# A change to a kernel

A Trainium2 kernel in raw Bass. Each change is traced through the code before it is run; then its result is given, and at the end why.

## The inputs

From the reference program:

~~~python
kernel_name = 'mk_seq_preln_d1_jaxref_r4_335a24'
~~~

The reference program's inputs, by name, type and shape:

~~~text
L0_attn_x: float32 [8, 1024, 256]
L0_attn_ln_g: float32 [256]
L0_attn_ln_b: float32 [256]
L0_attn_W_in: float32 [1024, 256]
L0_attn_conv_w: float32 [512, 4]
L0_attn_conv_b: float32 [512]
L0_attn_W_xp: float32 [48, 512]
L0_attn_W_dt: float32 [512, 16]
L0_attn_b_dt: float32 [512]
L0_attn_A_log: float32 [512, 16]
L0_attn_D: float32 [512]
L0_attn_W_out: float32 [256, 512]
L0_ffn_router_w: float32 [256, 8]
L0_ffn_router_b: float32 [8]
L0_ffn_we_gate: float32 [8, 256, 256]
L0_ffn_we_up: float32 [8, 256, 256]
L0_ffn_we_down: float32 [8, 256, 256]
~~~

## The kernel

This version passes the check below. Parts that the changes do not touch are left out, as marked.

~~~python
from contextlib import ExitStack
import numpy as np
import concourse.bass as bass
from concourse import mybir
F32 = mybir.dt.float32
U32 = mybir.dt.uint32
ALU = mybir.AluOpType
ACT = mybir.ActivationFunctionType
AX_X = mybir.AxisListType.X
P = 128
BATCH, SEQ, DM = 8, 1024, 256
DI, NS, TAPS, RANK = 512, 16, 4, 16
NE = 8
T = 512
NQ = BATCH * SEQ // T
QT = T // P
DC = DM // P
CC = DI // P
R = 4
G = NS // R
J = P // 32
UN = CC * G
EPS = 1e-5
CAP = NQ * T + P
ZERO_PAGE = NE * CAP
ROWS = ZERO_PAGE + P
RW = DM + 2
NOWHERE = 4.0 * NQ * T
LAST = 3 * NE - 2
NTH = 16
FIRST = -UN - 7
SCATTER = 8
LG, PL, WT = 2, 13, 3
NX, NY = 7, 2
# ... lines 35 to 40 stand in the diff
        self.ready = UN * (q + 1)
        self.nk = LAST if q == NQ - 1 else 2 * QT if q > 0 else 1
        self.tiles = before.tiles + before.nk if before else 0
        rows = [(k, t) for k in range(2) for t in range(QT)]
        a_slot = 2 if q >= NQ - 2 else 2
        self.scatter = {row: self.ready + SCATTER + n // a_slot for n, row in enumerate(rows)}
        self.swap = self.scatter[0, QT - 1]
        if q == NQ - 1:
            first = max(self.ready + TAIL_AT, before.at[-1] + 1)
            self.at = [first + k for k in range(self.nk)]
        elif q == NQ - 2:
# ... lines 52 to 89 left out
         3): ["D2"], (-1, 4): ["E2"], (0, 4): ["L2"], (1, 3): ["D3", "E3"], (2, 2): ["L3"], (17, 2): ["O0"],
         (18, 1): ["O1"], (20, 2): ["F0"], (20, 3): ["F1"], (21, 3): ["R0"], (24, 0): ["K0"]}
def listed(table, first, s, place):
    return [(q, k) for q in range(NQ) for k in (table if q > 0 else first).get((s - UN * q, place), [])]
def pieces(s, at, first):
# ... lines 95 to 100 stand in the diff
    return listed(TAKES, TAKES0, s, place)
TURNED, DOWN = [], []
for s in range(FIRST, TOTAL_SLOTS):
    for _ in tiles_in(s - 3, False):
        DOWN.append((s, len(TURNED)))
    for _ in tiles_in(s, False):
        TURNED.append((s, len(DOWN)))
RESULTS_BEFORE = [sum(d[0] < s for d in DOWN) for s, _ in TURNED]
TOKENS_BEFORE = [n for _, n in DOWN]
TOKENS_WITH = [sum(t[0] <= s for t in TURNED) for s, _ in DOWN]
LATE = len(TURNED)
RING = [item for s in range(FIRST, TOTAL_SLOTS) for place in range(5) for item in made_in(s, place)]
MADE = {item: k + 1 for k, item in enumerate(RING)}
TAKEN = {item: k + 1 for k, item in enumerate(RING)}
FIVE = sum(q == 0 and name[0] in "XUWPZ" or name == "D0" and q == 0 for q, name in RING)
# ... lines 116 to 124 left out
def mamba_moe(nc, x, w_in, w_xp, w_dt, w_out, w_moe, chan, a_log, ln_gb, r_w, r_b, consts, out):
    with ExitStack() as ctx:
        def sb(name, shape, dt=F32):
            return ctx.enter_context(nc.sbuf_tensor(name, shape, dt))
        def ps(name, shape):
            return ctx.enter_context(nc.psum_tensor(name, shape, F32))
        def sem(name):
            return ctx.enter_context(nc.semaphore(name))
# ... lines 133 to 140 left out
        d_conv = lies(2048, CC, TAPS, P)
# ... lines 142 to 147 left out
        REPS = 9222
        rep_all = lies(REPS, 2, 2, J * T)
        rep_dt = rep_all[:, :, 0].rearrange("p b (j t) -> p b j t", t=T)
        rep_dtu = rep_all[:, :, 1].rearrange("p b (j t) -> p b j t", t=T)
        hs = lies(REPS + 4 * J * T, 3, J, T)
        w_xp_s = sb("w_xp_s", [P, CC, RANK + 2 * NS])
        w_out_s = sb("w_out_s", [P, CC, DM])
        chan_s = sb("chan_s", [P, CC, TAPS + 3])
        a_s = sb("a_s", [P, UN, J])
# ... lines 157 to 162 left out
        before = const_s[:, P + 32:2 * P + 32]
        ones = const_s[:, 2 * P + 32 + NE:2 * P + 33 + NE].to_broadcast([P, P])
# ... lines 165 to 177 left out
        d_skip = sb("d_skip", [P, CC, P])
# ... lines 179 to 185 left out
        rst = sb("rst", [P, 2, QT, 13])
        halo = sb("halo", [P, CC, TAPS - 1])
        uc = sb("uc", [P, 2, CC, T])
        sz = sb("sz", [P, 2, CC, T])
        t_s = sb("t_s", [P, T])
# ... lines 191 to 196 stand in the diff
        ix = sb("ix", [P, QT, 8], U32)
        gap = sb("gap", [P, QT, 2])
        wv = sb("wv", [P, 2, QT])
        hot = sb("hot", [P, 2, QT, NE])
        r5 = sb("r5", [P, QT + 2, NE])
# ... lines 202 to 225 left out
        dA = ps("dA", [P, J, T])
# ... lines 227 to 230 left out
        bc_d = nc.dram_tensor("bc_d", (2 * NS, T), F32, kind="Internal").ap()
        dt_d = nc.dram_tensor("dt_d", (2, 2, CC, P, T), F32, kind="Internal").ap()
        sorted_x = nc.dram_tensor("sorted_x", (ROWS, RW), F32, kind="Internal").ap()
        s_w = sem("s_w")
        s_w2 = sem("s_w2")
        s_init = sem("s_init")
        s_diag = sem("s_diag")
        s_a = sem("s_a")
# ... lines 239 to 260 left out
        s_dtw = [sem(f"s_dtw{i}") for i in range(2)]
        s_b = [sem(f"s_brow{g}") for g in range(G)]
        s_c = [sem(f"s_crow{g}") for g in range(G)]
        s_rdt = [sem(f"s_rdt{i}") for i in range(2)]
        s_rdtu = [sem(f"s_rdtu{i}") for i in range(2)]
        s_exp = sem("s_exp")
# ... lines 267 to 277 stand in the diff
        s_x2w = sem("s_x2w")
        s_xf = sem("s_xf")
        s_lg = sem("s_lg")
        s_gap = sem("s_gap")
        s_ge = sem("s_ge")
# ... lines 283 to 286 left out
        s_past = sem("s_past")
        s_te = sem("s_te")
        s_sct = [[sem(f"s_sct{k}{i}") for i in range(2)] for k in range(2)]
        s_swap = sem("s_swap")
        s_xt = [sem(f"s_xt{i}") for i in range(NX)]
# ... lines 292 to 298 stand in the diff
        s_tg = sem("s_tg")
        s_td = sem("s_td")
        s_xv = sem("s_xv")
        s_yv = sem("s_yv")
        s_tanh = sem("s_tanh")
# ... lines 304 to 315 left out
        def wait(eng, s, value):
            if value > 0:
                eng.wait_ge(s, value)
# ... lines 319 to 328 left out
        def bank(q, name):
            k = BANK[q, name]
            return dA[:, k - 1, :] if k > 0 else ring[:, :]
        block = ctx.enter_context(nc.Block())
        @block.sync
        def _(sp):
            sp.dma_start(xs[:, 0], x_v[0]).then_inc(s_x[0], 16)
            skip = 2 * P + 32
            for dst, src in ((const_s[:, 0:skip], consts[:, 0:skip]), (const_s[:, skip:], consts[:, skip + P:]), (ln_s[:], ln_gb),
                             (chan_s[:], chan), (w_in_s[:], w_in)):
                sp.dma_start(dst, src).then_inc(s_w, 16)
            for dst, src in ((w_xp_s, w_xp), (w_dt_s, w_dt), (a_s, a_log), (w_out_s, w_out), (rw_s, r_w), (rb_s, r_b)):
                sp.dma_start(dst[:], src).then_inc(s_w2, 16)
# ... lines 342 to 346 left out
            def store_bc(q):
                wait(sp, s_ract, TAKEN[q, "P0"])
                for g in range(G):
                    wait(sp, s_b[g], 64 * q)
                    wait(sp, s_c[g], 64 * q)
                sp.dma_start(bc_d, xd[RANK:RANK + 2 * NS, :]).then_inc(s_bcw, 16)
            def load_b(q, g):
                wait(sp, s_bcw, 16 * q + 16)
                wait(sp, s_dbu, UN * q - G + g + 1)
                for r in range(R):
                    src = bc_d[R * g + r:R * g + r + 1, :].to_broadcast([32, T])
                    sp.dma_start(b_bc[32 * r:32 * r + 32, g, :], src).then_inc(s_b[g], 16)
# ... lines 359 to 374 stand in the diff
            def load_rep(q, c, part):
                used = G * (CC * q + c - 1)
                sp.wait_ge(s_dtw[c % 2], 32 * (2 * q + c // 2 + 1))
                wait(sp, s_exp, J * used)
# ... lines 379 to 386 stand in the diff
            def tile_row(eng, g, k):
                return eng.value_load(tb[0:1, g.b, k:k + 1], min_val=0, max_val=ZERO_PAGE)
            def load_tile(g, k):
                v = g.tiles + k
                if k == 0:
# ... lines 392 to 413 left out
            def no_tokens(e):
                sp.wait_ge(s_none, 2)
                if e < NE:
                    sp.wait_ge(s_pad, 1)
                    at = sp.value_load(te_pad[0:1, e:e + 1], min_val=0, max_val=ZERO_PAGE - T - P)
                    dst, n = sorted_x[bass.ds(at, T + P), :].rearrange("(k p) d -> p k d", p=P), (T + P) // P
                else:
                    dst, n = sorted_x[ZERO_PAGE:ROWS, :].rearrange("(k p) d -> p k d", p=P), 1
                sp.dma_start(dst, nothing.unsqueeze(1).to_broadcast([P, n, RW])).then_inc(s_zero, 16)
            def load_late(e):
                if e < 4:
                    sp.wait_ge(s_ring, max(MADE_ALL[NQ - 1, kind] for kind in "ZW"))
                elif e < 6:
                    sp.wait_ge(s_ring, MADE_ALL[NQ - 1, "D"])
                    sp.wait_ge(s_bcw, 16 * NQ)
                    for i in range(2):
                        sp.wait_ge(s_dtw[i], 64 * NQ)
                else:
# ... lines 432 to 438 stand in the diff
                front = 0 <= q + 1 < NQ
                for p, k in pieces(s, (-4, -1, 1, 6), (-10, -1, 3, 6)):
                    store_dt(p, k)
                if q >= 0 and front and n == 7 or s == -13:
                    store_bc(q + 1)
# ... lines 444 to 450 left out
                    load_tile(g, k)
                if q >= 0 and front and n >= 12:
                    load_b(q + 1, n - 12)
                if s == -12:
                    for g in range(G):
# ... lines 456 to 461 stand in the diff
                    load_rep(q + 1, 0, (0, 1))
                if 0 <= q < NQ and n - 1 in (0, 4, 8):
                    load_rep(q, (n - 1) // G + 1, (2, 3))
                if q >= 0 and front and n - 1 == 12 or s == -9:
                    load_rep(q + 1, 0, (2, 3))
                if n == 0 and 0 <= q < NQ:
                    load_c(q, G - 1)
                if front and n >= 13:
# ... lines 470 to 473 left out
                    for e, at in enumerate((11, 11, 12, 12, 13, 13, 14, 14, 15)):
                        if n == at:
                            no_tokens(e)
            sp.wait_ge(s_add, 16 * TILES)
            sp.wait_ge(s_x2w, 16 * NQ)
# ... lines 479 to 485 stand in the diff
                    last = pe.transpose(bank(q, f"X{c}")[:, i * P:(i + 1) * P], xn[:, i, c * P:(c + 1) * P], ident)
                last.then_inc(s_ring, 1)
            def in_proj(q, ch):
                name = f"U{ch}" if ch < CC else f"Z{ch - CC}"
                pe.wait_ge(s_ract, TAKEN_ALL[q, "X"])
# ... lines 491 to 500 left out
            def x_proj(q):
# ... lines 502 to 504 left out
                for c in range(CC):
                    last = pe.matmul(bank(q, "P0")[0:RANK + 2 * NS, :], w_xp_s[:, c, :], uc[:, q % 2, c, :], start=c == 0, stop=c == CC - 1)
# ... lines 507 to 510 left out
            def out_proj(q, a):
                pe.wait_ge(s_yg, CC * (q + 1))
                pe.wait_ge(s_xs, q + 1)
                for i in range(2 * a, 2 * a + 2):
                    for c in range(CC):
# ... lines 516 to 524 left out
            def router(q):
                pe.wait_ge(s_ract, TAKEN_ALL[q, "F"])
                pe.matmul(ring[:, 0:QT * NE].rearrange("p (i e) -> p i e", e=NE), const_s[0:1, 2 * P + 32 + NE:2 * P + 33 + NE].to_broadcast([1, P]),
                          rb_s[0:1, :].unsqueeze(1).to_broadcast([1, QT, NE]), start=True, stop=False, skip_group_check=True)
# ... lines 529 to 533 left out
            def ranks(q):
# ... lines 535 to 539 left out
                pe.matmul(rows[:, 0:n + 1], ident, r5[:, n:n + 1, :].to_broadcast([P, n + 1, NE]), start=True, stop=False, skip_group_check=True)
                pe.matmul(rows[:, n + 1:n + 2], ident, r5[:, n + 1:n + 2, :], start=False, stop=False, skip_group_check=True)
                for k in range(2):
                    pe.matmul(rows[:, 0:n], before, hot[:, k, 0:n, :], start=False, stop=False, skip_group_check=True)
                    for i in range(n):
                        later = n + 1 - i
                        last = pe.matmul(rows[:, i + 1:n + 2], ones, hot[:, k, i:i + 1, :].to_broadcast([P, later, NE]),
                                         start=False, stop=k == 1 and i == n - 1, skip_group_check=True)
                last.then_inc(s_ring, 1)
            def make(item):
# ... lines 550 to 557 left out
                if kind == "Z":
                    in_proj(q, CC + c)
# ... lines 560 to 567 left out
                if kind == "F":
                    transpose_xf(q, c)
                if kind == "R":
                    router(q)
                if kind == "K":
                    ranks(q)
# ... lines 574 to 586 stand in the diff
                last.then_inc(s_ymm, 1)
            def down(g, k):
                v = g.tiles + k
                pe.wait_ge(s_h, v + 1)
                pe.wait_ge(s_wdn[v % 2], by_parity(v))
                wait(pe, s_yv, v)
# ... lines 593 to 611 left out
                    for c in range(DC):
                        col = c * 2 * DM + f * P
                        last = pe.matmul(p_g[:, f, :], w_e[:, v % 2, col:col + P], xT[:, v % 2, c, :], start=c == 0, stop=c == DC - 1)
                last.then_inc(s_tg, 1)
            def late_transpose(g, k):
# ... lines 617 to 624 stand in the diff
                last.then_inc(s_ta, 1)
            expert = {}
            def late_gate_up(g, k):
                v = g.tiles + k
                pe.wait_ge(s_te, g.q + 1)
                e = expert[v] = pe.value_load(te[0:1, g.b, k:k + 1], min_val=0, max_val=NE - 1)
                pe.wait_ge(s_xv, v + 1)
                if v == LATE:
                    pe.wait_ge(s_yg, CC * NQ)
# ... lines 634 to 639 left out
            def late_turn(g, k):
# ... lines 641 to 643 left out
                for c in range(DC):
                    last = pe.transpose(dA[:, v % 2, c * P:(c + 1) * P], hT[:, v % 2, c, :], ident)
# ... lines 646 to 655 left out
            for s in range(FIRST, TOTAL_SLOTS):
# ... lines 657 to 664 left out
                if 0 < s <= UN * NQ:
                    weigh(s - 1)
# ... lines 667 to 677 left out
                    make(item)
                for item in made_in(s, 3):
                    make(item)
                for item in made_in(s, 4):
                    make(item)
# ... lines 683 to 695 stand in the diff
                act.activation(d_skip[:, c, :], ident, ACT.Copy, scale=chan_s[:, c, TAPS + 2:TAPS + 3]).then_inc(s_diag, 1)
            def totals(q):
                act.wait_ge(s_x[q % 3], 16 * (q // 3 + 1))
                wait(act, s_mean[0], q)
                for i in range(QT):
                    last = act.activation(xs[:, q % 3, i, :], xs[:, q % 3, i, :], ACT.Copy, accum_out=total[:, 0, i:i + 1])
                last.then_inc(s_tot, 1)
            def free(k, q):
# ... lines 704 to 708 left out
                elif q >= 2:
# ... lines 710 to 720 left out
            def norm_x(q):
                act.wait_ge(s_rs[0], q + 1)
                for i in range(QT):
                    last = act.activation(xn[:, i, :], xs[:, q % 3, i, :], ACT.Identity, scale=rst[:, 0, i, 5:6], bias=rst[:, 0, i, 7:8])
                last.then_inc(s_xn, 1)
                act.wait_ge(s_xn, q + 1)
                for i in range(QT):
                    last = act.activation(xs[:, q % 3, i, :], xs[:, q % 3, i, :], ACT.Identity, scale=rst[:, 0, i, 8:9], bias=rst[:, 0, i, 9:10])
                last.then_inc(s_xs, 1)
            def norm_x2(q):
                act.wait_ge(s_rs[1], q + 1)
                for i in range(QT):
                    last = act.activation(xf[:, q % 2, i, 0:DM], xs[:, q % 3, i, :], ACT.Identity, scale=rst[:, 1, i, 1:2], bias=rst[:, 1, i, 3:4])
                last.then_inc(s_xf, 1)
                act.wait_ge(s_tables, 5)
                act.activation(xf[:, q % 2, :, DM + 1].bitcast(U32), token[:, QT * q:QT * q + QT], ACT.Copy).then_inc(s_token, 1)
            def take_u(q, c):
                v = CC * q + c
                if v >= 2:
                    act.wait_ge(s_ring, MADE[(v - 2) // CC, f"W{(v - 2) % CC}"])
                head = zero3[:] if q % 2 == 0 else halo[:, c, :]
                act.activation(ubuf[:, c % 2, 0:TAPS - 1], head, ACT.Copy).then_inc(s_halo, 1)
                act.wait_ge(s_halo, v + 1)
                if q % 2 == 0:
                    act.activation(halo[:, c, :], bank(q, f"U{c}")[:, T - TAPS + 1:T], ACT.Copy)
                act.activation(ubuf[:, c % 2, TAPS - 1:], bank(q, f"U{c}"), ACT.Copy).then_inc(s_ract, 1)
            def take_conv(q, c):
                wait(act, s_yg, CC * (q - 2) + c + 1)
                act.activation(uc[:, q % 2, c, :], bank(q, f"W{c}"), ACT.Identity, bias=chan_s[:, c, TAPS:TAPS + 1]).then_inc(s_ract, 1)
            def take_z(q, c):
                if q >= 2:
                    act.wait_ge(s_ring, MADE_ALL[q - 2, "O"])
                act.activation(sz[:, q % 2, c, :], bank(q, f"Z{c}"), ACT.Copy).then_inc(s_ract, 1)
            def take_xd(q):
                wait(act, s_bcw, 16 * q)
                n = RANK + 2 * NS
                act.activation(xd[0:n, :], bank(q, "P0")[0:n, :], ACT.Copy).then_inc(s_ract, 1)
            def take_dt(q, c):
                wait(act, s_dtw[c % 2], 32 * (2 * q + c // 2))
                act.activation(dtub[:, c % 2, :], bank(q, f"D{c}"), ACT.Abs, bias=chan_s[:, c, TAPS + 1:TAPS + 2])
                act.activation(dtb[:, c % 2, :], bank(q, f"D{c}"), ACT.Relu, bias=chan_s[:, c, TAPS + 1:TAPS + 2]).then_inc(s_ract, 1)
            def exp_abs(q, c):
                v = CC * q + c
                act.wait_ge(s_ract, TAKEN[q, f"D{c}"])
                act.activation(dtub[:, c % 2, :], dtub[:, c % 2, :], ACT.Exp, scale=-1.0).then_inc(s_e, 1)
# ... lines 766 to 769 left out
                act.activation(t_s[:], t_s[:], ACT.Identity, bias=1.0, scale=-1.0).then_inc(s_s, 1)
            def log_one(q, c):
                act.wait_ge(s_t, CC * q + c + 1)
# ... lines 773 to 779 left out
            def take(item):
# ... lines 781 to 791 left out
                if kind == "X":
                    if q >= 1:
                        act.wait_ge(s_ring, MADE_ALL[q - 1, "Z"])
                    act.activation(xnT[:, c, :], bank(*item), ACT.Identity,
                                   scale=ln_s[:, 0, c:c + 1], bias=ln_s[:, 1, c:c + 1]).then_inc(s_ract, 1)
# ... lines 797 to 806 left out
                if kind == "O":
                    wait(act, s_mean[1], q)
                    for i in range(2):
                        last = act.activation(xs[:, q % 3, 2 * c + i, :], ring[:, i * DM:i * DM + DM], ACT.Copy,
                                              accum_out=total[:, 1, 2 * c + i:2 * c + i + 1])
                    last.then_inc(s_ract, 1)
                if kind == "F":
                    if q + 2 < NQ:
                        act.wait_ge(s_ring, MADE_ALL[q + 2, "X"])
                    act.activation(xfT[:, c, :], ring[:], ACT.Copy).then_inc(s_ract, 1)
                if kind == "R":
                    wait(act, s_lg, LG * q)
                    act.activation(lg[:], ring[:, 0:QT * NE].rearrange("p (i e) -> p i e", e=NE), ACT.Copy).then_inc(s_ract, 1)
                if kind == "K":
                    wait(act, s_state, q)
                    act.activation(r5[:], ring[:, 0:(QT + 2) * NE].rearrange("p (i e) -> p i e", e=NE), ACT.Copy).then_inc(s_ract, 1)
            def decay(u, j):
                q, n = u // UN, u % UN
                c = n // G
# ... lines 826 to 849 stand in the diff
            def second_weight(q):
                act.wait_ge(s_w12, WT * (q + 1))
                scattered_all(act, 0, q)
                act.activation(xf[:, q % 2, :, DM], wv[:, 1], ACT.Copy).then_inc(s_swap, 1)
            def take_xt(g, k):
# ... lines 855 to 857 left out
                src = dA[:, 2 + v % 2, 0:DM] if v >= LATE else p_a[:, 0:DM]
                act.activation(xT[:, v % 2], src.rearrange("p (c t) -> p c t", t=P), ACT.Copy).then_inc(s_xv, 1)
            def take_y(g, k):
# ... lines 861 to 865 left out
                act.activation(yt[:, v % NY, :], p_a[:, DM:2 * DM], ACT.Copy, scale=xt[:, v % NX, DM:DM + 1]).then_inc(s_yv, 1)
            def late_take(g, k):
# ... lines 868 to 870 left out
                act.activation(hT2[:, v % 2], dA[:, v % 2, 0:DM].rearrange("p (c t) -> p c t", t=P), ACT.Copy).then_inc(s_th, 1)
            def tanh(g, k):
# ... lines 873 to 875 left out
                act.activation(th[:, v % 2], gate(g, v), ACT.Tanh, scale=0.5).then_inc(s_tanh, 1)
            diagonals(0)
            for s in range(FIRST, TOTAL_SLOTS):
# ... lines 879 to 888 left out
                for p in ahead(s, 9, -19):
                    totals(p)
                if 0 <= s < UN * NQ and q % 2 == 0:
                    keep01(s)
                if n == 3 and 0 <= q - 1 < NQ:
# ... lines 894 to 899 stand in the diff
                    squares(0, p)
                if 0 <= s + 1 < UN * NQ:
                    decay(s + 1, 1)
                for item in taken_in(s, 1):
                    take(item)
                for item in taken_in(s, 2):
                    take(item)
# ... lines 907 to 928 stand in the diff
                    norm_x2(q - 1)
                if s in (FIRST + 3, FIRST + 4, FIRST + 5):
                    diagonals(s - FIRST - 2)
                if s == FIRST + 6:
                    decay_rates()
        @block.vector
        def _(dve):
            def tables():
                dve.wait_ge(s_w, 80)
                dve.tensor_reduce(lane[:, 0:1], before, AX_X, ALU.add).then_inc(s_tables, 1)
                dve.tensor_scalar(r5[:, QT, :], iota, float(CAP), None, ALU.mult).then_inc(s_tables, 1)
                dve.tensor_scalar(r5[:, QT + 1, :], iota, 0.0, None, ALU.mult).then_inc(s_tables, 1)
                dve.wait_ge(s_tables, 1)
                dve.tensor_scalar(lane[:, 1:2], lane[:, 0:1], -1.0, float(P - 1), ALU.mult, ALU.add).then_inc(s_tables, 1)
# ... lines 943 to 976 stand in the diff
                dve.tensor_tensor(sz[:, q % 2, c, :], yps[:], sz[:, q % 2, c, :], ALU.mult).then_inc(s_yg, 1)
            def route(q):
                count = [LG * q]
                def then(ins):
                    ins.then_inc(s_lg, 1)
                    count[0] += 1
                    dve.wait_ge(s_lg, count[0])
# ... lines 984 to 992 left out
                dve.tensor_tensor(hot[:], ix[:, :, 0:2].rearrange("p i k -> p k i").unsqueeze(3).to_broadcast([P, 2, QT, NE]),
                                  iota.unsqueeze(1).unsqueeze(1).to_broadcast([P, 2, QT, NE]), ALU.is_equal).then_inc(s_hot, 1)
            def weights(q):
                count = [WT * q]
                def then(ins):
                    ins.then_inc(s_w12, 1)
                    count[0] += 1
                    dve.wait_ge(s_w12, count[0])
# ... lines 1001 to 1003 left out
                then(dve.tensor_scalar(wv[:, 0], e, 1.0, 2.0, ALU.add, ALU.mult))
                then(dve.reciprocal(w0, wv[:, 0]))
                then(dve.tensor_tensor(wv[:, 1], w0, e, ALU.mult))
            def place(q):
                done = [PL * q]
                def step_of(ins):
                    ins.then_inc(s_place, 1)
                    done[0] += 1
                    return done[0]
# ... lines 1013 to 1019 stand in the diff
                                              rows_k[:, 0 if last else 1:NTH - 1 if last else NTH].unsqueeze(1).to_broadcast([P, NE, NTH - 1]),
                                              ALU.is_gt if last else ALU.is_ge))
                if q == NQ - 2:
                    dve.tensor_copy(te_pad[:], r5[:, QT, :]).then_inc(s_pad, 1)
                dve.wait_ge(s_place, a)
                a2 = step_of(dve.tensor_reduce(posf[:], row2[:], AX_X, ALU.add))
                dve.wait_ge(s_place, b)
                c = step_of(dve.tensor_reduce(count_e[:, 1:NE + 1], full[:, :, 1:NTH], AX_X, ALU.add))
# ... lines 1028 to 1031 left out
                e = step_of(dve.tensor_tensor_scan(upto[:], ones_e.to_broadcast([P, NE + 1]), count_e[:], 0.0, ALU.mult, ALU.add))
                dve.wait_ge(s_place, e)
                f = step_of(dve.tensor_tensor(past[:, 0:nk, 0:NE + 1], upto[:].unsqueeze(1).to_broadcast([P, nk, NE + 1]),
                                              iota_k[:, 0:nk].unsqueeze(2).to_broadcast([P, nk, NE + 1]), ALU.is_le))
                g5 = step_of(dve.scalar_tensor_tensor(base[:, 1:NE + 1], upto[:, 0:NE], -float(P), head[:], ALU.mult, ALU.add))
# ... lines 1037 to 1040 left out
                dve.tensor_reduce(tef[:, 0:nk], past[:, 0:nk, 1:NE], AX_X, ALU.add).then_inc(s_past, 1)
# ... lines 1042 to 1045 left out
                k = step_of(dve.tensor_tensor(past[:, 0:nk], past[:, 0:nk], step[:].unsqueeze(1).to_broadcast([P, nk, NE + 2]), ALU.mult))
                dve.wait_ge(s_place, j)
                dve.scalar_tensor_tensor(r5[:, QT + 1, :], taken[:], -float(P), r5[:, QT + 1, :], ALU.mult, ALU.add).then_inc(s_state, 1)
                dve.tensor_copy(te[:, g.b, 0:nk], tef[:, 0:nk])
                dve.wait_ge(s_place, k)
                m = step_of(dve.tensor_reduce(tbf[:, 0:nk], past[:, 0:nk], AX_X, ALU.add))
# ... lines 1052 to 1054 left out
            def activate(g, k):
                v = g.tiles + k
                dve.wait_ge(s_tanh, v + 1)
                dve.scalar_tensor_tensor(th[:, v % 2], th[:, v % 2], 1.0, gate(g, v), ALU.add, ALU.mult).then_inc(s_ga, 1)
# ... lines 1059 to 1061 left out
                else:
                    dve.wait_ge(s_turn, v - LATE - 1)
                dve.tensor_tensor(hT[:, v % 2], th[:, v % 2], up(g, v), ALU.mult).then_inc(s_h, 1)
            for s in range(FIRST, TOTAL_SLOTS):
                q, n = s // UN, s % UN
                unit = 0 <= s < UN * NQ
# ... lines 1068 to 1075 stand in the diff
                        place(p)
                if unit:
# ... lines 1078 to 1084 stand in the diff
                if tail and n == 0:
                    gated(q - 1, CC - 1)
                if n == 6 and tail:
# ... lines 1088 to 1093 stand in the diff
            pool.memset(base[:, NE + 1:NE + 2], float(ZERO_PAGE)).then_inc(s_init, 1)
            pool.memset(step[:, NE + 1:NE + 2], 1.0).then_inc(s_init, 1)
            pool.memset(count_e[:, 0:1], 0.0).then_inc(s_init, 1)
            pool.memset(xd[:], 0.0).then_inc(s_init, 1)
            pool.memset(nhalf[:], -0.5).then_inc(s_init, 1)
            pool.memset(eps[:], EPS).then_inc(s_init, 1)
            pool.memset(one[:], 1.0).then_inc(s_init, 1)
# ... lines 1101 to 1107 stand in the diff
                    return rst[:, k, :, i]
                def then(dst, a, b, op):
                    pool.tensor_tensor(dst, a, b, op).then_inc(s_pow[k], 1)
                    count[0] += 1
                    pool.wait_ge(s_pow[k], count[0])
                pool.wait_ge(s_sq[k], q + 1)
                wait(pool, s_xs if k == 0 else s_xf, q)
                then(col(12), square[:, k], share[:], ALU.mult)
                then(col(0), col(12), eps[:], ALU.add)
                then(col(1), col(0), nhalf[:], ALU.pow)
                if k == 1:
                    pool.tensor_tensor(col(3), col(11), col(1), ALU.mult).then_inc(s_rs[k], 1)
                    return
                then(col(9), col(11), col(1), ALU.mult)
                then(col(8), col(1), one[:], ALU.add)
                then(col(4), col(1), col(1), ALU.mult)
                then(col(6), col(4), col(12), ALU.mult)
                then(col(10), col(6), eps[:], ALU.add)
                then(col(3), col(10), nhalf[:], ALU.pow)
                pool.tensor_tensor(col(5), col(1), col(3), ALU.mult)
                pool.tensor_tensor(col(7), col(9), col(3), ALU.mult).then_inc(s_rs[k], 1)
            def mean(k, q):
# ... lines 1130 to 1134 left out
                pool.tensor_tensor(rst[:, k, :, 11], total[:, k], mshare[:], ALU.mult).then_inc(s_mean[k], 1)
            def drive(u):
                q, n = u // UN, u % UN
                c, g = n // G, n % G
                pool.wait_ge(s_rdtu[c % 2], 64 * (2 * q + c // 2 + 1))
                pool.wait_ge(s_b[g], 64 * (q + 1))
                wait(pool, s_ymm, u - 2)
                pool.tensor_tensor(hs[:, u % 3], rep_dtu[:, c % 2], b_bc[:, g, :].unsqueeze(1).to_broadcast([P, J, T]), ALU.mult).then_inc(s_dbu, 1)
# ... lines 1143 to 1152 stand in the diff
            def less_lost(q, c):
                v = CC * q + c
                pool.wait_ge(s_l, v + 1)
                pool.wait_ge(s_t, v + 1)
                pool.tensor_tensor(dtub[:, c % 2, :], dtub[:, c % 2, :], t_s[:], ALU.add).then_inc(s_sub, 1)
            def plus_relu(q, c):
                v = CC * q + c
                pool.wait_ge(s_sub, v + 1)
                pool.tensor_tensor(dtb[:, c % 2, :], dtb[:, c % 2, :], dtub[:, c % 2, :], ALU.add).then_inc(s_sp, 1)
            def dtu(q, c):
                pool.wait_ge(s_sp, CC * q + c + 1)
                pool.wait_ge(s_uc, q + 1)
                pool.tensor_tensor(dtub[:, c % 2, :], dtb[:, c % 2, :], uc[:, q % 2, c, :], ALU.mult).then_inc(s_dt, 1)
# ... lines 1166 to 1175 left out
            def add_rows(g, k):
# ... lines 1177 to 1181 left out
                pool.indirect_dma_start(out=out_rows, out_offset=bass.IndirectOffsetOnAxis(ap=number, axis=0), in_=yt[:, v % NY, :], in_offset=None,
                                        bounds_check=NQ * T - 1, oob_is_err=False, compute_op=ALU.add).then_inc(s_add, 16)
            def no_token():
                pool.wait_ge(s_ring, MADE_ALL[NQ - 2, "O"])
                pool.memset(nothing, 0.0).then_inc(s_none, 1)
                pool.wait_ge(s_none, 1)
                pool.memset(nothing[:, DM + 1:DM + 2].bitcast(U32), int(NOWHERE)).then_inc(s_none, 1)
            for s in range(FIRST, TOTAL_SLOTS):
# ... lines 1190 to 1195 stand in the diff
                    add_rows(g, k)
                for g, k in tiles_in(s - 5, True):
                    add_rows(g, k)
                for p, k, t in scattered(s):
# ... lines 1200 to 1207 stand in the diff
                    no_token()
                for p, k in pieces(s, (-8, -3, 0, 2), (-11, -1, 1, 2)):
                    less_lost(p, k)
                if n == 2 and 0 <= q - 1 < NQ:
                    mean(1, q - 1)
                for p, k in pieces(s, (-7, -2, 0, 4), (-11, -1, 1, 4)):
                    plus_relu(p, k)
                for p, k in pieces(s, (-9, -4, -1, 1), (-12, -3, 0, 1)):
                    round_off(p, k)
                for p, k in pieces(s, (-6, -2, 0, 4), (-11, -1, 1, 4)):
                    dtu(p, k)
def program(nc, args):
    mamba_moe(nc, *args)
def kernel(**inputs):
    import concourse.bacc as bacc
    from concourse.bass_utils import run_bass_kernel_spmd
    i = {k[3:]: np.asarray(v) for k, v in inputs.items()}
    def rows(a, k):
        return a.reshape(k, P, -1).transpose(1, 0, 2)
# ... lines 1227 to 1230 left out
    chan = np.concatenate([rows(i["attn_conv_w"], CC)] + [cols(i[n], CC)[:, :, None] for n in
                          ("attn_conv_b", "attn_b_dt", "attn_D")], axis=2)
    a_log = i["attn_A_log"].reshape(CC, J, 32, G, R).transpose(4, 2, 0, 3, 1).reshape(P, UN, J)
# ... lines 1234 to 1241 left out
    arrays = {
        "x": i["attn_x"],
        "w_in": rows(i["attn_W_in"].T, DC),
        "w_xp": rows(i["attn_W_xp"].T, CC),
        "w_dt": w_dt,
        "w_out": rows(i["attn_W_out"].T, CC),
# ... lines 1248 to 1265 left out
~~~

## The check

Each version is built for the chip and then run in the instruction-level simulator with its race detector on. The run must end, and the outputs must be finite and agree with the reference within bounds. A version can fail by a data race, a semaphore race, a deadlock, NaN or inf, wrong values, a read of memory that it has not written, or a refusal by the build. The simulator fills memory that was never written with NaN and refuses most reads of bytes that still belong to an earlier tile. The race detector takes semaphore waits and drains, with what follows from them, as order. Queue order serves between TensorE's matmuls and transposes, except in the row-tile case below; on another engine it does not order a compute instruction's write after an earlier compute instruction's read, whatever the distance. It also counts as data races, when nothing orders them, two engines on one PSUM bank and 32-partition quadrant, reads included; two matmuls from different row tiles of one tiling mode into one bank and quadrant; and two Pool instructions in which different Q7 cores both read or both write the same 16 partitions, the cores being counted from each operand's start partition. A wait on an engine's compute instruction covers its earlier compute instructions. Most reads of SBUF or PSUM bytes last written under another tensor's name are refused, padding included.

## Change 1, to the kernel above

~~~diff
--- before.py
+++ after.py
@@ -35,6 +35,15 @@
 LATE_FROM = UN * NQ + 1
 TILE_AT = [17, 20, 22, 24, 26, 28, 29, 31]
 TAIL_AT = 9
+NEVER = 3.0e38
+SLOWEST = -1.0e-30
+POOLED = (1, 4, 7, 10, 13)
+def pooled(u):
+    return u % UN in POOLED
+def pooled_to(u):
+    return sum(pooled(v) for v in range(u + 1))
+def kept_to(u):
+    return u + 1 - pooled_to(u)
 class Batch:
     def __init__(self, q, before):
         self.q, self.b = q, q % 3
@@ -95,6 +104,8 @@
     return [(q, c) for q in range(NQ) for c in range(CC) if s == UN * q + (at if q > 0 else first)[c]]
 def ahead(s, n, second):
     return [q for q in range(NQ) if s == (second if q == 1 else UN * (q - 2) + n)]
+def firsts(s):
+    return [(s // UN, s % UN // G)] if 0 <= s < UN * NQ and s // UN % 2 == 1 and s % G == 0 else []
 def made_in(s, place):
     return listed(MAKES, MAKES0, s, place)
 def taken_in(s, place):
@@ -191,6 +202,8 @@
         b_bc = sb("b_bc", [P, G, T])
         c_bc = sb("c_bc", [P, G, T])
         carry = sb("carry", [P, UN, J])
+        dt0 = sb("dt0", [P, 2, J, 2])
+        e0 = sb("e0", [P, G, J])
         xf = sb("xf", [P, 2, QT, RW])
         lg = sb("lg", [P, QT, NE])
         mx = sb("mx", [P, QT, 8])
@@ -267,11 +280,16 @@
         s_dbu = sem("s_dbu")
         s_scan = sem("s_scan")
         s_carry01 = sem("s_carry01")
-        s_carry2 = sem("s_carry2")
+        s_carry23 = sem("s_carry23")
+        s_m23 = sem("s_m23")
+        s_h23 = sem("s_h23")
+        s_rate = sem("s_rate")
+        s_dt0 = [sem(f"s_dt0{i}") for i in range(2)]
+        s_first = sem("s_first")
+        s_e0 = sem("s_e0")
+        s_w0 = sem("s_w0")
+        s_inject = sem("s_inject")
         s_m01 = sem("s_m01")
-        s_m2 = sem("s_m2")
-        s_h3 = sem("s_h3")
-        s_carry3 = sem("s_carry3")
         s_hp = sem("s_hp")
         s_ymm = sem("s_ymm")
         s_yg = sem("s_yg")
@@ -292,7 +310,6 @@
         s_wall = sem("s_wall")
         s_turn = sem("s_turn")
         s_th = sem("s_th")
-        s_last = sem("s_last")
         s_wgu = [sem(f"s_wgu{i}") for i in range(2)]
         s_wdn = [sem(f"s_wdn{i}") for i in range(2)]
         s_ta = sem("s_ta")
@@ -359,16 +376,17 @@
             def load_c(q, g):
                 used = UN * q - G + g + 1
                 wait(sp, s_bcw, 16 * q + 16)
-                wait(sp, s_m2, used)
-                wait(sp, s_hp, used)
-                if q % 2 == 1:
-                    sp.wait_ge(s_last, UN * (q // 2) + UN - G + g + 1)
+                wait(sp, s_m01, used)
+                wait(sp, s_m23, kept_to(used - 1))
+                wait(sp, s_hp, pooled_to(used - 1))
                 for r in range(R):
                     src = bc_d[NS + R * g + r:NS + R * g + r + 1, :].to_broadcast([32, T])
                     sp.dma_start(c_bc[32 * r:32 * r + 32, g, :], src).then_inc(s_c[g], 16)
             def store_dt(q, c):
                 wait(sp, s_rdt[c % 2], 64 * (2 * (q - 2) + c // 2 + 1))
                 wait(sp, s_rdtu[c % 2], 64 * (2 * (q - 2) + c // 2 + 1))
+                if q % 2 == 1:
+                    wait(sp, s_dt0[c % 2], 64 * (2 * (q // 2 - 1) + c // 2 + 1))
                 sp.wait_ge(s_dt, CC * q + c + 1)
                 for k, src in enumerate((dtb, dtub)):
                     sp.dma_start(dt_d[q % 2, k, c], src[:, c % 2, :]).then_inc(s_dtw[c % 2], 16)
@@ -379,8 +397,15 @@
                 wait(sp, s_dbu, used)
                 for k, (dst, s) in enumerate(((rep_dt, s_rdt), (rep_dtu, s_rdtu))):
                     src = dt_d[q % 2, k, c].rearrange("(j d) t -> d j t", j=J)
+                    skip = 1 if k == 0 else 0
                     for r in part:
-                        sp.dma_start(dst[32 * r:32 * r + 32, c % 2], src).then_inc(s[c % 2], 16)
+                        sp.dma_start(dst[32 * r:32 * r + 32, c % 2, :, skip:], src[:, :, skip:]).then_inc(s[c % 2], 16)
+            def load_first(q, c):
+                sp.wait_ge(s_dtw[c % 2], 32 * (2 * q + c // 2 + 1))
+                wait(sp, s_first, CC * (q // 2) + c - 1)
+                src = dt_d[q % 2, 0, c].rearrange("(j d) t -> d j t", j=J)
+                for r in range(R):
+                    sp.dma_start(dt0[32 * r:32 * r + 32, c % 2], src[:, :, 0:2]).then_inc(s_dt0[c % 2], 16)
             def store_x2(q):
                 wait(sp, s_ract, TAKEN_ALL[q, "O"])
                 sp.dma_start(out_v[q], xs[:, q % 3]).then_inc(s_x2w, 16)
@@ -432,7 +457,7 @@
                     sp.wait_ge(s_exp, J * (UN * NQ - G))
                     sp.wait_ge(s_dbu, UN * NQ - G)
                 sp.dma_start(arena[:, 6 * DM * e:6 * DM * (e + 1)], w_moe[e]).then_inc(s_wall, 16)
-            sp.wait_ge(s_init, 11)
+            sp.wait_ge(s_init, 12)
             sp.wait_ge(s_w2, 96)
             for s in range(FIRST, TOTAL_SLOTS):
                 q, n = s // UN, s % UN
@@ -456,6 +481,10 @@
                         load_b(0, g)
                 if q == NQ - 1 and n in (4, 5, 6, 7, 9, 10, 13, 14):
                     load_late((4, 5, 6, 7, 9, 10, 13, 14).index(n))
+                if 0 <= q < NQ and q % 2 == 1 and n in (0, 4, 8):
+                    load_first(q, n // G + 1)
+                if q >= 0 and front and q % 2 == 0 and n == 12:
+                    load_first(q + 1, 0)
                 if 0 <= q < NQ and n in (0, 4, 8):
                     load_rep(q, n // G + 1, (0, 1))
                 if q >= 0 and front and n == 12 or s == -9:
@@ -479,7 +508,7 @@
         @block.tensor
         def _(pe):
             pe.wait_ge(s_w, 80)
-            pe.wait_ge(s_init, 11)
+            pe.wait_ge(s_init, 12)
             def transpose_x(q, c):
                 pe.wait_ge(s_xn, q + 1)
                 for i in range(QT):
@@ -574,13 +603,14 @@
             def weigh(u):
                 q, n = u // UN, u % UN
                 c, g = n // G, n % G
-                if q % 2 == 0:
-                    pe.wait_ge(s_last, UN * (q // 2) + n + 1)
                 if g == 0:
                     wait(pe, s_yg, CC * q + c)
                     pe.matmul(yps[:], d_skip[:, c, :], uc[:, q % 2, c, :], start=True, stop=False, skip_group_check=True)
-                pe.wait_ge(s_m2, u + 1)
-                pe.wait_ge(s_hp, u + 1)
+                pe.wait_ge(s_m01, u + 1)
+                if pooled(u):
+                    pe.wait_ge(s_hp, pooled_to(u))
+                else:
+                    pe.wait_ge(s_m23, kept_to(u))
                 for j in range(J):
                     last = pe.matmul(yps[32 * j:32 * j + 32, :], sumsel, hs[:, u % 3, j, :],
                                      start=False, stop=g == G - 1, skip_group_check=True)
@@ -617,8 +647,9 @@
                 v = g.tiles + k
                 pe.wait_ge(s_xt[v % NX], 16 * (v // NX + 1))
                 if v == LATE:
-                    pe.wait_ge(s_m2, UN * NQ)
-                    pe.wait_ge(s_h3, UN * NQ)
+                    pe.wait_ge(s_m01, UN * NQ)
+                    pe.wait_ge(s_m23, kept_to(UN * NQ - 1))
+                    pe.wait_ge(s_h23, pooled_to(UN * NQ - 1))
                 wait(pe, s_xv, v - 1)
                 for c in range(DC):
                     last = pe.transpose(dA[:, 2 + v % 2, c * P:(c + 1) * P], xt[:, v % NX, c * P:(c + 1) * P], ident)
@@ -683,13 +714,10 @@
         @block.scalar
         def _(act):
             act.wait_ge(s_w, 80)
-            act.wait_ge(s_init, 11)
+            act.wait_ge(s_init, 12)
             def decay_rates():
                 act.wait_ge(s_w2, 96)
                 act.activation(a_s[:], a_s[:], ACT.Exp).then_inc(s_a, 1)
-                act.wait_ge(s_a, 1)
-                act.activation(a_s[:], a_s[:], ACT.Copy, scale=-1.0).then_inc(s_a, 1)
-                act.wait_ge(s_a, 2)
             def diagonals(c):
                 for k in range(TAPS):
                     act.activation(d_conv[:, c, k, :], ident, ACT.Copy, scale=chan_s[:, c, k:k + 1]).then_inc(s_diag, 1)
@@ -826,24 +854,31 @@
                 act.wait_ge(s_rdt[c % 2], 64 * (2 * q + c // 2 + 1))
                 if u == 0:
                     act.wait_ge(s_ract, TAKEN[RING[FIVE - 1]])
-                wait(act, s_m01 if j < 2 else s_m2 if j == 2 else s_h3, u)
-                if u > 0 and (u - 1) // UN % 2 == 0 and j != 3:
-                    act.wait_ge(s_carry01 if j < 2 else s_carry2, UN * ((u - 1) // UN // 2) + (u - 1) % UN + 1)
+                if u == 0:
+                    act.wait_ge(s_rate, 1)
+                if j < 2:
+                    wait(act, s_m01, u)
+                elif u > 0 and pooled(u - 1):
+                    act.wait_ge(s_h23, pooled_to(u - 1))
+                elif u > 0:
+                    act.wait_ge(s_m23, kept_to(u - 1))
+                if u > 0 and (u - 1) // UN % 2 == 0:
+                    act.wait_ge(s_carry01 if j < 2 else s_carry23, UN * ((u - 1) // UN // 2) + (u - 1) % UN + 1)
                 act.activation(dA[:, j, :], rep_dt[:, c % 2, j, :], ACT.Exp, scale=a_s[:, n, j:j + 1]).then_inc(s_exp, 1)
             def keep01(u):
                 act.wait_ge(s_m01, u + 1)
                 act.activation(carry[:, u % UN, 0:2], dA[:, 0:2, T - 1], ACT.Copy).then_inc(s_carry01, 1)
-            def keep2(u):
-                act.wait_ge(s_m2, u + 1)
-                act.activation(carry[:, u % UN, 2:3], dA[:, 2, T - 1:T], ACT.Copy).then_inc(s_carry2, 1)
-            def keep3(u):
-                q, n = u // UN, u % UN
-                count = UN * (q // 2) + n + 1
-                act.wait_ge(s_h3, u + 1)
-                act.activation(carry[:, n, 3:4], hs[:, u % 3, 3, T - 1:T], ACT.Copy).then_inc(s_carry3, 1)
-                act.wait_ge(s_carry3, count)
-                act.wait_ge(s_c[n % G], 64 * (q + 1))
-                act.activation(hs[:, u % 3, 3, T - 1:T], carry[:, n, 3:4], ACT.Copy, scale=c_bc[:, n % G, T - 1:T]).then_inc(s_last, 1)
+            def keep23(u):
+                if pooled(u):
+                    act.wait_ge(s_h23, pooled_to(u))
+                    ends = hs[:, u % 3, 2:4, T - 1]
+                else:
+                    act.wait_ge(s_m23, kept_to(u))
+                    ends = dA[:, 2:4, T - 1]
+                act.activation(carry[:, u % UN, 2:4], ends, ACT.Copy).then_inc(s_carry23, 1)
+            def first_decay(q, c):
+                act.wait_ge(s_first, CC * (q // 2) + c + 1)
+                act.activation(e0[:], e0[:], ACT.Exp).then_inc(s_e0, 1)
             def gap_exp(q):
                 act.wait_ge(s_gap, q + 1)
                 act.activation(gap[:, :, 1], gap[:, :, 0], ACT.Exp).then_inc(s_ge, 1)
@@ -894,6 +929,8 @@
                     squares(1, q - 1)
                 for g, k in tiles_in(s - 4, True):
                     take_y(g, k)
+                for p, c in firsts(s + 1):
+                    first_decay(p, c)
                 if 0 <= s + 1 < UN * NQ:
                     decay(s + 1, 0)
                 for p in ahead(s, 9, -16):
@@ -907,22 +944,19 @@
                 for p in range(NQ):
                     if s == UN * (p + 1) + 7:
                         gap_exp(p)
-                if 0 <= s + 1 < UN * NQ:
-                    decay(s + 1, 3)
                 for g, k in tiles_in(s - 3, False):
                     take_y(g, k)
                 for item in taken_in(s, 3):
                     take(item)
-                if 0 <= s < UN * NQ and q % 2 == 0:
-                    keep2(s)
                 for item in taken_in(s, 4):
                     take(item)
                 for g, k in tiles_in(s):
                     take_xt(g, k)
+                if 0 <= s < UN * NQ and q % 2 == 0:
+                    keep23(s)
                 if 0 <= s + 1 < UN * NQ:
                     decay(s + 1, 2)
-                if 0 <= s < UN * NQ and q % 2 == 0:
-                    keep3(s)
+                    decay(s + 1, 3)
                 for g, k in tiles_in(s - 1):
                     tanh(g, k)
                 if n == 3 and 0 <= q - 1 < NQ:
@@ -943,34 +977,39 @@
                 dve.wait_ge(s_tables, 4)
                 dve.tensor_scalar(token[:], rows_k, lane[:, 1:2], None, ALU.add).then_inc(s_tables, 1)
                 dve.tensor_scalar(past[:, :, NE + 1], rows_k[:, 0:LAST], 1.0, None, ALU.mult).then_inc(s_tables, 1)
-            def scan(u, j):
+            def rates():
+                dve.wait_ge(s_a, 1)
+                dve.tensor_scalar(a_s[:], a_s[:], -1.0, SLOWEST, ALU.mult, ALU.min).then_inc(s_rate, 1)
+            def add_carry(u):
                 q, n = u // UN, u % UN
-                first = q % 2 == 0
-                init = 0.0 if first else carry[:, n, j:j + 1]
-                out_ap = hs[:, u % 3, j, :] if j == 3 else dA[:, j, :]
-                dve.wait_ge(s_exp, J * u + (1, 2, 4, 3)[j])
                 dve.wait_ge(s_dbu, u + 1)
-                if not first:
-                    dve.wait_ge((s_carry01, s_carry01, s_carry2, s_carry3)[j], UN * (q // 2) + n + 1)
-                return dve.tensor_tensor_scan(out_ap, dA[:, j, :], hs[:, u % 3, j, :], init, ALU.mult, ALU.add)
-            def unit_first(u):
+                dve.wait_ge(s_w0, CC * (q // 2) + n // G + 1)
+                dve.tensor_tensor(hs[:, u % 3, :, 0], hs[:, u % 3, :, 0], carry[:, n, :], ALU.add).then_inc(s_inject, 1)
+            def scan(u, j, out):
+                q, n = u // UN, u % UN
+                dve.wait_ge(s_exp, J * u + j + 2)
+                dve.wait_ge(s_dbu, u + 1)
+                if q % 2 == 1:
+                    dve.wait_ge(s_inject, UN * (q // 2) + n + 1)
+                return dve.tensor_tensor_scan(out.rearrange("p j t -> p (j t)"), dA[:, j:j + 2].rearrange("p j t -> p (j t)"),
+                                              hs[:, u % 3, j:j + 2].rearrange("p j t -> p (j t)"), 0.0, ALU.mult, ALU.add)
+            def weigh(u, j):
                 q, n = u // UN, u % UN
                 g = n % G
-                scan(u, 0)
-                scan(u, 1).then_inc(s_scan, 1)
-                dve.wait_ge(s_scan, 2 * u + 1)
                 dve.wait_ge(s_c[g], 64 * (q + 1))
-                dve.tensor_tensor(hs[:, u % 3, 0:2], dA[:, 0:2], c_bc[:, g, :].unsqueeze(1).to_broadcast([P, 2, T]),
-                                  ALU.mult).then_inc(s_m01, 1)
-            def unit_third(u):
-                scan(u, 3).then_inc(s_h3, 1)
+                return dve.tensor_tensor(hs[:, u % 3, j:j + 2], dA[:, j:j + 2], c_bc[:, g, :].unsqueeze(1).to_broadcast([P, 2, T]), ALU.mult)
+            def unit_first(u):
+                scan(u, 0, dA[:, 0:2]).then_inc(s_scan, 1)
+                dve.wait_ge(s_scan, kept_to(u) + pooled_to(u) + kept_to(u - 1))
+                weigh(u, 0).then_inc(s_m01, 1)
             def unit_second(u):
-                scan(u, 2).then_inc(s_scan, 1)
+                if pooled(u):
+                    scan(u, 2, hs[:, u % 3, 2:4]).then_inc(s_h23, 1)
+                else:
+                    scan(u, 2, dA[:, 2:4]).then_inc(s_scan, 1)
             def unit_last(u):
-                q, n = u // UN, u % UN
-                g = n % G
-                dve.wait_ge(s_scan, 2 * u + 2)
-                dve.tensor_tensor(hs[:, u % 3, 2], dA[:, 2], c_bc[:, g, :], ALU.mult).then_inc(s_m2, 1)
+                dve.wait_ge(s_scan, u + 1 + kept_to(u))
+                weigh(u, 2).then_inc(s_m23, 1)
             def gated(q, c):
                 dve.wait_ge(s_ymm, UN * q + G * (c + 1))
                 dve.wait_ge(s_sz, q + 1)
@@ -1013,7 +1052,7 @@
                 g, last = ALL[q], q == NQ - 1
                 nk = g.nk
                 dve.wait_ge(s_ract, TAKEN[q, "K0"])
-                dve.wait_ge(s_init, 11)
+                dve.wait_ge(s_init, 12)
                 dve.wait_ge(s_tables, 6)
                 a = step_of(dve.tensor_tensor(row2[:], hot[:], r5[:, 0:QT, :].unsqueeze(1).to_broadcast([P, 2, QT, NE]), ALU.mult))
                 b = step_of(dve.tensor_tensor(full[:, :, 1:NTH], r5[:, QT + 1, :].unsqueeze(2).to_broadcast([P, NE, NTH - 1]),
@@ -1068,8 +1107,6 @@
                 tail = 0 <= q - 1 < NQ
                 if unit:
                     unit_first(s)
-                if unit:
-                    unit_third(s)
                 for p in range(NQ):
                     if s == UN * (p + 1) + 8:
                         weights(p)
@@ -1078,7 +1115,9 @@
                     unit_second(s)
                 for g, k in tiles_in(s - 2):
                     activate(g, k)
-                if unit:
+                if (s + 1) // UN % 2 == 1 and 0 <= s + 1 < UN * NQ:
+                    add_carry(s + 1)
+                if unit and not pooled(s):
                     unit_last(s)
                 if unit and n in (4, 8, 12):
                     gated(q, n // G - 1)
@@ -1088,6 +1127,8 @@
                     route(q - 1)
                 if s == FIRST + 4:
                     tables()
+                if s == FIRST + 7:
+                    rates()
         @block.gpsimd
         def _(pool):
             pool.memset(base[:, 0:1], 0.0).then_inc(s_init, 1)
@@ -1101,7 +1142,8 @@
             pool.memset(share[:], 1.0 / DM).then_inc(s_init, 1)
             pool.memset(mshare[:], -1.0 / DM).then_inc(s_init, 1)
             pool.memset(zero3[:], 0.0).then_inc(s_init, 1)
-            pool.wait_ge(s_init, 11)
+            pool.memset(rep_dt[:, :, :, 0], NEVER).then_inc(s_init, 1)
+            pool.wait_ge(s_init, 12)
             def deviation(k, q):
                 count = [(9 if k == 0 else 3) * q]
                 def col(i):
@@ -1143,10 +1185,24 @@
             def weigh(u):
                 q, n = u // UN, u % UN
                 g = n % G
-                pool.wait_ge(s_h3, u + 1)
+                pool.wait_ge(s_h23, pooled_to(u))
+                if q % 2 == 0:
+                    pool.wait_ge(s_carry23, UN * (q // 2) + n + 1)
                 pool.wait_ge(s_c[g], 64 * (q + 1))
-                end = T - 1 if q % 2 == 0 else T
-                pool.tensor_tensor(hs[:, u % 3, 3, 0:end], hs[:, u % 3, 3, 0:end], c_bc[:, g, 0:end], ALU.mult).then_inc(s_hp, 1)
+                pool.tensor_tensor(hs[:, u % 3, 2:4], hs[:, u % 3, 2:4], c_bc[:, g, :].unsqueeze(1).to_broadcast([P, 2, T]),
+                                   ALU.mult).then_inc(s_hp, 1)
+            def first_rates(q, c):
+                pool.wait_ge(s_dt0[c % 2], 64 * (2 * (q // 2) + c // 2 + 1))
+                pool.wait_ge(s_rate, 1)
+                wait(pool, s_w0, CC * (q // 2) + c)
+                pool.tensor_tensor(e0[:], a_s[:, G * c:G * c + G, :], dt0[:, c % 2, :, 0].unsqueeze(1).to_broadcast([P, G, J]),
+                                   ALU.mult).then_inc(s_first, 1)
+            def first_carry(q, c):
+                v = CC * (q // 2) + c
+                pool.wait_ge(s_e0, v + 1)
+                pool.wait_ge(s_carry01, UN * (q // 2) + G * c + G)
+                pool.wait_ge(s_carry23, UN * (q // 2) + G * c + G)
+                pool.tensor_tensor(carry[:, G * c:G * c + G, :], carry[:, G * c:G * c + G, :], e0[:], ALU.mult).then_inc(s_w0, 1)
             def round_off(q, c):
                 pool.wait_ge(s_s, CC * q + c + 1)
                 pool.tensor_tensor(t_s[:], t_s[:], dtub[:, c % 2, :], ALU.add).then_inc(s_t, 1)
@@ -1190,6 +1246,8 @@
                 q, n = s // UN, s % UN
                 if 0 <= s + 1 < UN * NQ:
                     drive(s + 1)
+                for p, c in firsts(s + 1):
+                    first_carry(p, c)
                 for p in ahead(s, 9, -19):
                     mean(0, p)
                 for g, k in tiles_in(s - 4, False):
@@ -1200,8 +1258,10 @@
                     scatter(p, k, t)
                 for p in ahead(s, 10, -16):
                     deviation(0, p)
-                if 0 <= s < UN * NQ:
+                if 0 <= s < UN * NQ and pooled(s):
                     weigh(s)
+                for p, c in firsts(s + 2):
+                    first_rates(p, c)
                 if n == 3 and 0 <= q - 1 < NQ:
                     deviation(1, q - 1)
                 if s == UN * (NQ - 1) + 8:
~~~

### Trace

1. Hunks in order.
 - Constants NEVER, SLOWEST, POOLED; helpers `pooled_to`, `kept_to`, `firsts`.
 - SBUF `dt0` and `e0`, 64 bytes a partition each.
 - Semaphores: five names removed, ten added.
 - SP: `load_c` waits, `store_dt` wait on `s_dt0`, `load_rep` skips column 0 of `rep_dt`, new `load_first`; `s_init` 11 becomes 12.
 - PE: `weigh` and the LATE waits.
 - ACT: `decay_rates` loses its negation; `decay` waits; `keep23`; `first_decay`; decays 2 and 3 come after `keep23`.
 - DVE: `rates`, `add_carry`, scans over two `dA` banks, kept or pooled weighing.
 - Pool: memset of `rep_dt[:, :, :, 0]`, two-row `weigh`, `first_rates`, `first_carry`.

2. Does one scan over 1024 elements leak row j into row j+1? Column 0 of `rep_dt` holds 3e38. `rates` gives a_s = min(-exp(a), -1e-30), so the product is at most -3e8, or -inf when |a| passes about 1.13. By the Trainium skill on ScalarE activation, Exp of -inf is 0. The element dA[j+1, 0] is therefore 0 and the state restarts at the drive term. At row j the initial state 0.0 does the same. No inf is stored.

3. Is column 0 always written? The Pool memset is the twelfth `s_init` increment, and ACT, PE, SP, Pool and `place` wait for 12. `load_rep` with `skip=1` writes columns 1 to 511 only, dst and src both [32, J, 511]; `rep_dtu` still gets all 512. Late weights e=6 and 7 cover arena words 9216 to 12287, inside buffer 0 (9222 to 13317), and wait for `s_exp` J*(UN*NQ-G), after c=2 of the last batch. The last c=3 uses buffer 1, so its NEVER column survives. What aliases the region before the start is in left-out lines.

4. The true first decay. Batch 1 needs exp(a*dt[0])*carry added to column 0. `first_rates` forms a*dt0 for four units, `first_decay` exponentiates, `first_carry` multiplies the carry, `add_carry` adds it to `hs[..., 0]`. The scan then gives dA0*carry + drive, as before. Even batches inject nothing.

5. `s_scan` counts. Each unit adds 1 for rows 0 and 1, each kept unit 1 more. u=0: wait 1+kept_to(-1)=1. Unit 0 is kept, so `unit_last` waits 2. u=1 is pooled: first waits 2+1=3, and rows 2 and 3 go to `s_h23`=1. u=2: first 4, last 3+2=5. u=63: 64 + kept_to(62); with 20 pooled units kept_to(62)=43, giving 107, and the last wait is 108. They agree. `s_exp` waits are J*u+2 and J*u+4, matching ACT's new order 0,1,2,3.

6. Can ACT and DVE meet on a PSUM bank, or ACT overwrite unread dA? decay(u,0/1) waits `s_m01` u. decay(u,2/3) waits `s_h23` after a pooled unit (the scan is the last dA reader) or `s_m23` after a kept one. In even batches the carry counts are added. `keep23` on a kept unit waits `s_m23`; on a pooled one it reads hs. `keep01` reads banks 0 and 1 after m01 while DVE may use 2 and 3: different banks. The LATE transpose waits m01 64, m23 44, h23 20. These close it.

7. The pooled hs: the scan writes hs[2:4], ACT copies column 511, Pool multiplies in place. Does Pool overwrite before the copy? `pool.wait_ge(s_carry23, UN * (q // 2) + n + 1)` in even batches orders it; u=33 (q=2, n=1) waits 18, the 18th keep. PE waits `s_hp` pooled_to(u). `drive(u)` refills the slot after `s_ymm` u-2, so unit u-3 has been read.

8. e0, dt0 and carry. e0 is rewritten after `s_w0` has reached CC*(q//2)+c, the previous product's completion. dt0 slot reuse: c=2 waits `s_first` 1, c=3 waits 2, q=3 c=0 waits 3, q=3 c=1 waits 4; each is the last reader of that slot. The two DMA groups on one `s_dt0[i]` are thus never in flight together. This meets the DMA warning in the Trainium skill about sharing a semaphore. dt_d reuse: q=3 waits 64*(c//2+1), the q=1 load of that c; q=1 gives a value of 0 or less and is skipped. For carry, `add_carry` waits `s_w0`; keep01(32) waits m01 33, after DVE's earlier reads.

9. `load_c(q+1, 0)` at n=13: used=13 for q=0, needing unit 12: m01 13, m23 kept_to(12)=9, hp pooled_to(12)=4. g=1 needs unit 13, pooled, hp 5. Unit 12+g is the last user of row g, so all readers are covered; ACT no longer reads c_bc.

10. Deadlock on the new chain? For unit 16: SP slot 12 issues `load_first(1,0)` after `store_dt(1,0)` of the same slot; Pool slot 14 `first_rates`; ACT slot 15 `first_decay`; Pool slot 15 `first_carry` (carry counts 4, long met); DVE slot 15 `add_carry(16)` after drive(16). For c=3: load at slot 24, rates 26, carry 27, counts 16 met. No backward edge appears.

11. Second cycle: Pool `weigh(s)` now waits for ACT's `keep23(s)`. Would an ACT item ahead of it wait for Pool work after `weigh(s)`? `log_one` needs `round_off`, at offsets -9, -4, -1, 1, where slots n=7 and n=1 are pooled. The slot of `log_one` is in left-out lines; `less_lost` is one slot later for three columns, so a place in that later slot fits. `norm_x2`, which needs Pool's `deviation(1)`, comes after `keep23`. The printed lines form no cycle.

12. Operands: Pool touches only SBUF; each DVE instruction has at most one PSUM input; scans span two adjacent banks, [P,1024] in all three views. `rates` waits `s_a` 1, and decay(0) and `first_rates` wait `s_rate`. The semaphore total grows by five; the full list is not printed.

13. Weighing: counts, resets and carry mathematics hold. The riskiest new access is Pool's in-place multiply of hs[2:4] against ACT's copy, closed by the `s_carry23` wait. What remains open is the hidden ACT slot of `log_one` and the aliases around the rep area. A pass is the forecast.

Verdict before the run: it passes the check (chance of passing: 77 in 100).

### Result

The version produced NaN or inf.

~~~text
NonfiniteError: dt.float32@arena_set+9222:[[23558, 128], [1, 512]]_scaled_and_biased has 96 nonfinite elements, 0.146484375%
~~~

## Trying a fix

The message concerns the scaled input of an ACT activation over `arena_set+9222`: `REPS` is 9222, so this is row 0 of `rep_dt` buffer 0, 128 partitions by 512 columns, read by `decay`. Column 0 holds `NEVER = 3.0e38`. Its product with a rate beyond about -1.13 overflows fp32 to -inf. The 96 elements fit column 0 in three of the four 32-partition groups, likely larger rates beside a finite 1. Step 2 foresaw the -inf but took Exp's zero as enough; the check rejects the infinite input itself. The repair needs a constant whose product stays finite yet makes Exp zero at `SLOWEST`. `NEVER` is stored once and used by every row and buffer, so changing it there mends them all: 1.0e33 gives -1000 at -1e-30 and stays finite up to |a| of about 3.4e5.

~~~diff
--- before.py
+++ after.py
@@ -36,5 +36,5 @@
 TILE_AT = [17, 20, 22, 24, 26, 28, 29, 31]
 TAIL_AT = 9
-NEVER = 3.0e38
+NEVER = 1.0e33
 SLOWEST = -1.0e-30
 POOLED = (1, 4, 7, 10, 13)
~~~

Every product in column 0 now lies at or below -1000 and stays finite for |a| up to about 3.4e5, so Exp still gives 0 and the joined scans still restart at each row. No count, wait or space total moves. The run stopped at an early decay, so later work of the change, the injected carry and the pooled weighing, is still unproved; the traced counts hold, and a pass is likely. Chance of passing: 80 in 100.

The patched version deadlocked.

~~~text
DeadlockException: Deadlock detected!
simulate(): machine quiescent with 24 timeline(s) still parked — deadlock:
  Core 0: PL waits for ACT, ACT waits for PL.
  Core 0: PL is stuck at I-28736 (EventSemaphore, just before kernel.py:1192): s_carry23 (Sem151) is 1 and must be >= 2. ACT I-15260 (Activation, kernel.py:878) would add 1, but comes 2 instructions after I-15256, where ACT is stuck; 126 more instructions would add to it.
  Core 0: ACT is stuck at I-15256 (Activation, kernel.py:796): s_sub (Sem132) is 2 and must be >= 3. PL I-28740 (TensorTensor, kernel.py:1213) would add 1, but comes 3 instructions after I-28736, where PL is stuck; 61 more instructions would add to it.
  Core 0: PE is stuck at I-7245 (Matmult, kernel
~~~

### A second try, on top of the first

The first cause held: the overflow is gone, and a deadlock it hid shows. Pool stands in `weigh(1)` at the new `s_carry23` wait, 1 of 2. ACT I-15260, `keep23(1)`, would add it, but comes after I-15256, which needs `s_sub` 3. Pool's `less_lost(0, 2)` gives that third count: its offset for column 2 is slot 1, but in that slot's list it follows `weigh(1)`. I-15256 is likely part of `E3`, listed at `(1, 3)`, with a left-out `s_sub` wait. The change made Pool wait for ACT ahead of work that ACT needs first. The copy must precede the in-place multiply, so the wait stays; `weigh(s)` has to move behind all four piece loops of its slot. Placing it there would also cover the same slip in another pooled slot, if there is one, such as at a `round_off` at slot 7.

~~~diff
--- before.py
+++ after.py
@@ -1259,6 +1259,4 @@
                 for p in ahead(s, 10, -16):
                     deviation(0, p)
-                if 0 <= s < UN * NQ and pooled(s):
-                    weigh(s)
                 for p, c in firsts(s + 2):
                     first_rates(p, c)
@@ -1277,4 +1275,6 @@
                 for p, k in pieces(s, (-6, -2, 0, 4), (-11, -1, 1, 4)):
                     dtu(p, k)
+                if 0 <= s < UN * NQ and pooled(s):
+                    weigh(s)
 def program(nc, args):
     mamba_moe(nc, *args)
~~~

In slot 1 Pool now gives `s_sub` 3 before it waits, so ACT reaches `keep23(1)` and then Pool multiplies. Every wait and count stays, and `drive(s + 2)` still follows. The new risk is a piece in a pooled slot that needs ACT work of the next slot behind PE's wait for `s_hp`; the printed places show none, though later batches' places are left out. Injected carries remain unrun. A pass is more likely than not. Chance of passing: 70 in 100.

The patched version passed the check.

The pass confirms both patches together; it was not run on a chip. The second breaks the printed Pool-ACT wait cycle. The first leaves the decay 0, as before. `E3` with a left-out wait stays a guess, as does any cycle at slot 7. The reported cycle needs `weigh(1)` behind the `less_lost` loop only; that it "has to move behind all four piece loops" is more than the message shows, and the other three are a precaution. In odd batches `weigh(s)` also moves behind the four loops, though its `s_carry23` wait is even-batch only: it loses its earlier place in Pool's slot.

## Why change 1 failed

Two rules decide. The first comes from the message: the simulator tests the scaled and biased intermediate, not only stored results. Before the change, column 0 of `rep_dt` held a loaded step size and no sentinel. The Trainium skill's page on ScalarE activation LUTs states, as measured, that Exp maps -Inf after the affine to 0. By that page a chip would get the intended zero, so only the checker objects; not run on a chip.

The second rule: when two engines run their instructions in order, each may wait only for work that the other reaches without first needing what stands behind the wait. Before the change, `weigh` on Pool waited for DVE's `s_h3` and for the DMA count `s_c`. In even batches it left column T-1 to ACT's `keep3`, so it needed no ACT copy. Taking whole rows made it wait for one. A wait cycle of this kind does not depend on the checker.

The trace in hindsight. Step 2 computed the first fault and dismissed it: the product is "-inf when |a| passes about 1.13", closed by "No inf is stored". The check's fault list names NaN or inf without limiting it to stored values. The skill page settles the chip's result, not what the simulator rejects. Step 13 left this risk out.

Step 11 asked the right question about Pool and ACT, but looked only at `log_one` and `norm_x2`. `t_s` is a single buffer that `less_lost` reads, so its next writer has to wait for that read; `pieces` puts `less_lost(0, 2)` in slot 1, which is pooled, after `weigh(1)`. Its "The printed lines form no cycle" left that chain unfollowed, and step 13 took the `s_carry23` wait as closing a race without its cost.

Step 6 used a wrong end. `NQ = BATCH * SEQ // T` is 16 and `UN` is 16, so there are 256 units, not 64. The LATE waits are m01 256, m23 176 and h23 80, not 64, 44 and 20. Step 5's figures for u=63 hold. Step 11 says that `less_lost` is one slot later than `round_off` for three columns; that holds in batch 0 only, and from batch 1 on it is all four. Step 3 put arena words 9216 to 12287 inside buffer 0; the first six lie before it.

To carry over. Under this check, keep the scaled and biased value of an activation finite in fp32, even where the function maps -inf to a finite result. When a change adds a wait between two engines, list what the waited engine needs from the waiting one before it reaches the awaited instruction, and place the wait behind that work.
